# A change to a kernel

A Trainium2 kernel in raw Bass. Each change is traced through the code before it is run; then its result is given, and at the end why.

## The inputs

From the reference program:

~~~python
kernel_name = 'mk_adaln_d1_jaxref_r8_18fe11'
_drawn_inputs = setup_inputs
def setup_inputs(seed: int=0):
    np.random.seed(seed)
    _w = jnp.asarray
    def _L0_attn_setup():
        import jax, jax.numpy as jnp
        import numpy as np
        MAX_DISTANCE = 10
        SCALE = 0.01
        def distance_bias(seq_len):
            idx = jnp.arange(seq_len, dtype=jnp.float32)
            d = jnp.abs(idx[None, :] - idx[:, None])
            return jnp.clip(d, 0.0, MAX_DISTANCE) * SCALE
        key = jax.random.key(seed)
        k1, k2 = jax.random.split(key)
        B, S, D_IN, D_OUT = (8, 256, 128, 128)
        x = jax.random.normal(k1, (B, S, D_IN), dtype=jnp.float32)
        W = jax.random.normal(k2, (D_IN, D_OUT), dtype=jnp.float32) * (1.0 / np.sqrt(D_IN))
        b = jnp.zeros((D_OUT,), dtype=jnp.float32)
        return {'x': x, 'W': W, 'b': b}
    _L0_attn_in = _L0_attn_setup()
    def _L0_ffn_setup():
        import jax, jax.numpy as jnp
        import numpy as np
        DIM = 128
        def _reference_tuple_inner(x, W_r, W_k, W_v, mu_r, mu_k):
            B, T, C = x.shape
            x_prev = jnp.concatenate([jnp.zeros((B, 1, C), x.dtype), x[:, :-1, :]], axis=1)
            xr = mu_r * x + (1.0 - mu_r) * x_prev
            xk = mu_k * x + (1.0 - mu_k) * x_prev
            r = jax.nn.sigmoid(jnp.einsum('btc,dc->btd', xr, W_r))
            k = jnp.einsum('btc,dc->btd', xk, W_k)
            k_act = jnp.square(jax.nn.relu(k))
            out = r * jnp.einsum('btc,dc->btd', k_act, W_v)
            new_state = x[:, -1, :]
            return (out, new_state)
        key = jax.random.key(seed)
        ks = jax.random.split(key, 6)
        B, T, C = (8, 256, DIM)
        x = jax.random.normal(ks[0], (B, T, C), dtype=jnp.float32)
        s = 1.0 / np.sqrt(C)
        W_r = jax.random.uniform(ks[1], (C, C), jnp.float32, -s, s)
        W_k = jax.random.uniform(ks[2], (C, C), jnp.float32, -s, s)
        W_v = jax.random.uniform(ks[3], (C, C), jnp.float32, -s, s)
        mu_r = jax.random.uniform(ks[4], (C,), jnp.float32)
        mu_k = jax.random.uniform(ks[5], (C,), jnp.float32)
        return {'x': x, 'W_r': W_r, 'W_k': W_k, 'W_v': W_v, 'mu_r': mu_r, 'mu_k': mu_k}
    _L0_ffn_in = _L0_ffn_setup()
    _L0_c = _w((lambda *s: np.random.randn(*s).astype(np.float32) * 0.05)(8, 128))
    _L0_wmod = _w((lambda *s: np.random.randn(*s).astype(np.float32) * 0.05)(128, 6 * 128) * 128 ** (-0.5))
    _d = {'L0_attn_x': _L0_attn_in['x'], 'L0_attn_W': _L0_attn_in['W'], 'L0_attn_b': _L0_attn_in['b'], 'L0_ffn_W_r': _L0_ffn_in['W_r'], 'L0_ffn_W_k': _L0_ffn_in['W_k'], 'L0_ffn_W_v': _L0_ffn_in['W_v'], 'L0_ffn_mu_r': _L0_ffn_in['mu_r'], 'L0_ffn_mu_k': _L0_ffn_in['mu_k'], 'L0_c': _L0_c, 'L0_wmod': _L0_wmod}
    _x0 = _d['L0_attn_x']
    _d['L0_attn_x'] = jax.random.normal(jax.random.fold_in(jax.random.key(seed), 1), (8, 512, 128), dtype=_x0.dtype)
    del _x0
    return _d
def setup_inputs(seed=0):
    import zlib
    import numpy as np
    out = dict(_drawn_inputs(seed))
    spreads = {'L0_attn_b': (0.0, 0.308)}
    factors = {'L0_ffn_W_r': 8.0,
     'L0_ffn_W_k': 3.071,
     'L0_ffn_W_v': 2.839,
     'L0_ffn_mu_r': 8.0,
     'L0_ffn_mu_k': 4.788}
    for name, (base, spread) in spreads.items():
        noise = np.random.default_rng([zlib.crc32(name.encode()), seed]).standard_normal(out[name].shape)
        drawn = base * np.exp(spread * noise) if base else spread * noise
        out[name] = jnp.asarray(drawn.astype(out[name].dtype))
    for name, factor in factors.items():
        out[name] = (out[name] * factor).astype(out[name].dtype)
    return out
~~~

## The kernel

This version passes the check below. Lines that stand in the diff are not repeated here, as marked.

~~~python
from contextlib import ExitStack
import concourse.bass as bass
from concourse import mybir
ALU = mybir.AluOpType
ACT = mybir.ActivationFunctionType
F32 = mybir.dt.float32
F32R = mybir.dt.float32r
I32 = mybir.dt.int32
P = 128
EPS = 1e-5
MAX_DISTANCE = 10
# ... lines 12 to 18 stand in the diff
    attn_w: bass.AP,
    attn_b: bass.AP,
    w_r: bass.AP,
    w_k: bass.AP,
    w_v: bass.AP,
    mu_r: bass.AP,
    mu_k: bass.AP,
    cond: bass.AP,
    wmod: bass.AP,
    out: bass.AP,
):
    B, S, D = x.shape
    NT = S // P
    H = S // 2
    WIDE = (2 * NT - 1) * P
    assert D == P and S == NT * P and NT == 4
    with ExitStack() as ctx:
        def sb(name, shape, dt=F32):
            return ctx.enter_context(nc.sbuf_tensor(name, shape, dt))
        def bank(name):
            return ctx.enter_context(nc.psum_tensor(name, [P, 512], F32))
        def sem(name):
            return ctx.enter_context(nc.semaphore(name))
# ... lines 42 to 47 stand in the diff
        neg_half = sb("neg_half", [P, NT])
        wa = sb("wa", [P, D])
        ffn_w = sb("ffn_w", [P, 3, D])
        ffn_wT = sb("ffn_wT", [P, 3, D])
        wrT, wkT, wvT = (ffn_wT[:, n] for n in range(3))
        vecs = sb("vecs", [P, 3])
        b_col, mu_r_col, mu_k_col = (vecs[:, n:n + 1] for n in range(3))
# ... lines 55 to 69 stand in the diff
        xs = sb("xs", [P, B, NT, D])
        ys = sb("ys", [P, B, NT, D])
        st1, mv1, ve1, nm1, rstd1, sh1 = (
            sb(n, [P, NT] + d) for n, d in (("st1", [6]), ("mv1", [2]), ("ve1", []), ("nm1", []),
                                            ("rstd1", []), ("sh1", [])))
        st2, mv2, ve2, nm2, rstd2, sh2 = (
            sb(n, [P, NT] + d) for n, d in (("st2", [6]), ("mv2", [2]), ("ve2", []), ("nm2", []),
                                            ("rstd2", []), ("sh2", [])))
        xn = sb("xn", [P, NT, D])
        hT = sb("hT", [P, S])
        fT = sb("fT", [P, S])
        fT_hi = sb("fT_hi", [P, S], F32R)
        fT_lo = sb("fT_lo", [P, S], F32R)
        ftok = sb("ftok", [P, NT, D + 1])
        mx = sb("mx", [P, NT])
        nmx = sb("nmx", [P, NT, 2], F32R)
        nmx_row = sb("nmx_row", [2, S], F32R)
        pT = sb("pT", [P, NT, S])
        rl = sb("rl", [P, NT])
        xn2 = sb("xn2", [P, NT, D])
        h2T = sb("h2T", [P, S + 1])
        dT = sb("dT", [P, S])
        xkT = sb("xkT", [P, S])
        xrT = sb("xrT", [P, S])
        krT = sb("krT", [P, S])
        kaT = sb("kaT", [P, S])
        wv_g = sb("wv_g", [P, D])
        th_r = sb("th_r", [P, S])
        gv = sb("gv", [P, S])
        E = [bank(f"scores{i}") for i in range(NT)]
        O = [bank(f"pv{i}") for i in range(2)]
# ... lines 101 to 115 stand in the diff
        pe_ftok, dve_ftok, pe_scores, dve_max, dve_nmx_hi, dve_nmx, pe_nmx, act_nmx = (
            sem(n) for n in ("pe_ftok", "dve_ftok", "pe_scores", "dve_max", "dve_nmx_hi", "dve_nmx",
# ... lines 118 to 125 stand in the diff
            sem(n) for n in ("pe_k", "act_relu", "act_ka", "pool_wv", "pe_r", "act_tanh", "pe_v",
                             "dve_gv", "pool_y", "dve_y", "stored"))
        def blk(j):
            return slice(j * P, (j + 1) * P)
        def blocks(h):
            return range(2 * h, 2 * h + 2)
        def half(h):
            return slice(h * H, (h + 1) * H)
        def at_least(eng, s, value):
            if value > 0:
                eng.wait_ge(s, value)
        LAST = B - 1
# ... lines 138 to 143 stand in the diff
            def tokens(dram, b, js):
# ... lines 145 to 150 stand in the diff
            for n, dram in enumerate((w_r, w_k, w_v)):
# ... lines 152 to 162 stand in the diff
                sp.wait_ge(pool_y, b + 1)
                sp.dma_start(tokens(out, b, range(NT)), ys[:, b]).then_inc(stored, 16)
            for h in range(2):
                sp.wait_ge(dve_y, h + 1)
                sp.dma_start(tokens(out, LAST, blocks(h)), ys[:, LAST, 2 * h:2 * h + 2]).then_inc(stored, 16)
            sp.wait_ge(stored, 16 * (B + 1))
        @block.gpsimd
        def _(pool):
            pool.memset(ident[:], 0.0).then_inc(pool_ident, 1)
            pool.wait_ge(pool_ident, 1)
# ... lines 173 to 197 stand in the diff
                pool.wait_ge(dve_gv, b + 1)
# ... lines 199 to 215 stand in the diff
                    pool.wait_ge(act_fT_hi, t + 3)
                    pool.wait_ge(pe_scores, NT * (t + 1))
                    pool.tensor_tensor(fT_lo[:], fT[:], fT_hi[:].bitcast(F32), ALU.subtract).then_inc(pool_fT_lo, 1)
                if t == LAST:
                    gated_wv(LAST - 1)
                if 0 <= t:
                    rstd2_of(t)
            gated_wv(LAST)
            add_mix(LAST - 1)
# ... lines 225 to 231 stand in the diff
                                         bias=sh[:, j:j + 1])
                ins.then_inc(done, 1)
            def modulate(dst, src, b, m, done):
                act.activation(dst, src, ACT.Identity, scale=modT[:, b, m + 1:m + 2],
                               bias=modT[:, b, m:m + 1]).then_inc(done, 1)
            def f_parts(dst, hi, src):
                act.activation(dst, src, ACT.Identity, bias=b_col).then_inc(act_fT, 1)
                act.activation(hi, src, ACT.Identity, bias=b_col).then_inc(act_fT_hi, 1)
            def exp(t, i):
                act.wait_ge(pe_shift, NT * t + i + 1)
                act.activation(pT[:, i], E[i][:], ACT.Exp).then_inc(act_exp, 1)
            def squared_relu(n, cols, src):
                act.wait_ge(pe_k, n + 1)
                act.activation(krT[:, cols], src, ACT.Relu).then_inc(act_relu, 1)
                act.wait_ge(act_relu, n + 1)
                at_least(act, pe_v, min(n, LAST))
                act.activation(kaT[:, cols], krT[:, cols], ACT.Square).then_inc(act_ka, 1)
            def tanh(n, cols, src):
                act.wait_ge(pe_r, n + 1)
                at_least(act, dve_gv, min(n, LAST))
# ... lines 252 to 271 stand in the diff
                if is_mixed(t - 2):
                    tanh(t - 2, slice(0, S), C[:])
                if 0 <= t:
                    act.wait_ge(pe_nmx, t + 1)
                    act.copy(nmx_row[:], O[0][0:2, :]).then_inc(act_nmx, 1)
                if 0 < t + 1 < B:
                    act.wait_ge(pe_xnT, t + 3)
                    act.wait_ge(pe_fT, t + 2)
                    modulate(hT[:], O[1][:], t + 1, 0, act_hT)
                if 0 <= t:
                    at_least(act, pe_pv, 2 * t)
                    exp(t, 0)
                    exp(t, 1)
                if is_mixed(t - 1):
                    act.wait_ge(pe_h2T, t)
                    at_least(act, dve_xr, t - 1)
                    modulate(h2T[:, 1:S + 1], C[:], t - 1, 2, act_h2T)
                if 0 <= t:
                    exp(t, 2)
                    exp(t, 3)
                if 0 < t + 1 < B:
                    act.wait_ge(pe_fT, t + 3)
                    act.wait_ge(pe_ftok, t + 1)
                    if t == 0:
                        act.wait_ge(dve_fT_lo0, 2)
# ... lines 297 to 321 stand in the diff
        @block.vector
        def _(dve):
# ... lines 324 to 329 stand in the diff
            def stats(b, js, st, mv, s_st, s_mv, seen):
                for j in js:
                    dve.bn_stats(st[:, j], xs[:, b, j]).then_inc(s_st, 1)
                for n, j in enumerate(js):
                    dve.wait_ge(s_st, seen + n + 1)
# ... lines 335 to 350 stand in the diff
                nxt = slice(prev.start + 1, prev.stop + 1)
                dve.tensor_tensor(dT[:, cols], h2T[:, nxt], h2T[:, prev], ALU.subtract).then_inc(dve_d, 1)
                dve.wait_ge(dve_d, n + 1)
                at_least(dve, pe_k, min(n, LAST))
                dve.scalar_tensor_tensor(xkT[:, cols], dT[:, cols], mu_k_col, h2T[:, prev], ALU.mult,
                                         ALU.add).then_inc(dve_xk, 1)
                at_least(dve, pe_r, min(n, LAST))
                dve.scalar_tensor_tensor(xrT[:, cols], dT[:, cols], mu_r_col, h2T[:, prev], ALU.mult,
                                         ALU.add).then_inc(dve_xr, 1)
            def gated_v(n, cols, src):
                dve.wait_ge(pe_v, n + 1)
# ... lines 362 to 395 stand in the diff
                    at_least(dve, dve_nmx, t)
                    if t == 0:
                        dve.wait_ge(dve_bias, 1)
                    for i in range(NT):
                        dve.wait_ge(pe_scores, NT * t + i + 1)
                        dve.tensor_tensor_reduce(E[i][:], E[i][:], bias[:, (NT - 1 - i) * P:(NT - 1 - i) * P + S],
                                                 1.0, LOWEST, ALU.add, ALU.max, mx[:, i:i + 1]).then_inc(dve_max, 1)
                    dve.wait_ge(dve_max, NT * (t + 1))
                    at_least(dve, pe_nmx, t)
                    dve.tensor_scalar(nmx[:, :, 0], mx[:], -1.0, None, ALU.mult).then_inc(dve_nmx_hi, 1)
                    dve.wait_ge(dve_nmx_hi, t + 1)
# ... lines 407 to 412 stand in the diff
                    dve.tensor_tensor(ftok[:, :, 0:D], A[:].rearrange("p (j d) -> p j d", j=NT),
                                      gates[:, t, 0:1].to_broadcast([P, NT, D]), ALU.mult).then_inc(dve_ftok, 1)
                if 1 < t + 2 < B:
                    stats1(t + 2)
                if is_mixed(t - 2):
                    gated_v(t - 2, slice(0, S), C[:])
                if is_mixed(t - 1):
                    mixed_tokens(t - 1, slice(0, S), slice(0, S))
                if 0 <= t:
                    at_least(dve, dve_x1, NT * t)
                    at_least(dve, pool_ve2, 4 * t)
                    at_least(dve, dve_mv2, 2 * t)
                    for h in range(2):
                        ob = O[h][:, 0:2 * (D + 1)].rearrange("p (j d) -> p j d", j=2)
                        dve.wait_ge(pe_pv, 2 * t + h + 1)
                        dve.reciprocal(rl[:, 2 * h:2 * h + 2], ob[:, :, D]).then_inc(dve_rl, 1)
                        dve.wait_ge(dve_rl, 2 * t + h + 1)
                        for j in range(2):
                            n = 2 * h + j
                            dve.scalar_tensor_tensor(xs[:, t, n], ob[:, j, 0:D], rl[:, n:n + 1], xs[:, t, n],
# ... lines 433 to 441 stand in the diff
                dve.tensor_tensor(ys[:, LAST, 2 * h:2 * h + 2], xs[:, LAST, 2 * h:2 * h + 2],
                                  gv[:, half(h)].rearrange("p (j d) -> p j d", j=2), ALU.add).then_inc(dve_y, 1)
        @block.tensor
# ... lines 445 to 451 stand in the diff
                        mm = pe.transpose(dst(j), lhsT(j), rhs)
                    else:
                        mm = pe.matmul(dst(j), lhsT(j), rhs, start=True, stop=True)
                mm.then_inc(done, 1)
            pe.wait_ge(pool_ident, 2)
# ... lines 457 to 492 stand in the diff
                    each_block(range(NT), lambda j: C[:, blk(j)], lambda j: xrT[:, blk(j)], wrT, pe_r)
                if 0 <= t:
                    each_block(range(NT), lambda j: A[:, blk(j)], lambda j: fT[:, blk(j)], ident[:], pe_ftok, True)
                    pe.wait_ge(dve_nmx, t + 1)
                    at_least(pe, dve_x1, NT * t)
# ... lines 498 to 504 stand in the diff
                    pe.wait_ge(act_ka, t - 1)
                    pe.wait_ge(pool_wv, t - 1)
                    each_block(range(NT), lambda j: C[:, blk(j)], lambda j: kaT[:, blk(j)], wv_g[:], pe_v)
                if 0 <= t:
                    pe.wait_ge(act_nmx, t + 1)
                    for i in range(NT):
                        pe.matmul(E[i][:], ones_r[:], nmx_row[:], start=False, stop=True,
                                  skip_group_check=True).then_inc(pe_shift, 1)
                if is_mixed(t - 1):
                    pe.wait_ge(act_xn2, 2 * t)
                    at_least(pe, dve_gv, t - 1)
                    if t == 1:
                        pe.wait_ge(act_wT, 1)
                    each_block(range(NT), lambda j: C[:, blk(j)], lambda j: xn2[:, j], ident[:], pe_h2T, True)
                if 0 < t + 1 < B:
                    pe.wait_ge(act_hT, t + 3)
                    pe.wait_ge(dve_ftok, t + 1)
                    pe.matmul(A[:], wa[:], hT[:], start=True, stop=True).then_inc(pe_fT, 1)
                if 0 <= t:
                    pe.wait_ge(dve_ftok, t + 1)
                    for h in range(2):
                        for k in range(NT):
                            if h == 0:
                                pe.wait_ge(act_exp, NT * t + k + 1)
                            for j in range(2):
                                mm = pe.matmul(O[h][:, j * (D + 1):(j + 1) * (D + 1)], pT[:, k, blk(2 * h + j)],
                                               ftok[:, k], start=(k == 0 and j == 0), stop=(k == NT - 1),
                                               skip_group_check=True)
                        mm.then_inc(pe_pv, 1)
# ... lines 534 to 542 stand in the diff
                pe.matmul(E[2 + h][:, 0:H], wkT, xkT[:, half(h)], start=True, stop=True).then_inc(pe_k, 1)
            def last_r(h):
                pe.wait_ge(dve_xr, LAST + h + 1)
                pe.wait_ge(act_h2T, LAST + h + 1)
                each_block(blocks(h), lambda j: E[h][:, blk(j % 2)], lambda j: xrT[:, blk(j)], wrT, pe_r)
            def last_v(h):
                pe.wait_ge(act_ka, LAST + h + 1)
# ... lines 550 to 562 stand in the diff
            last_k(1)
            last_v(0)
            last_r(1)
            last_v(1)
_INS = ["L0_attn_x", "L0_attn_W", "L0_attn_b", "L0_ffn_W_r", "L0_ffn_W_k", "L0_ffn_W_v", "L0_ffn_mu_r",
        "L0_ffn_mu_k", "L0_c", "L0_wmod"]
_OUTS = [((8, 512, 128), "float32")]
def kernel(**inputs):
    import numpy as _np
    import concourse.bacc as _bacc
    from concourse import mybir as _mybir
    from concourse.bass_utils import run_bass_kernel_spmd as _run
    nc = _bacc.Bacc("TRN2", target_bir_lowering=False, num_devices=1)
    arrays, args = {}, []
    for name in _INS:
        a = _np.ascontiguousarray(inputs[name])
        arrays[f"in_{name}_dram"] = a
        args.append(nc.dram_tensor(f"in_{name}_dram", a.shape, _mybir.dt.from_np(a.dtype), kind="ExternalInput").ap())
    for i, (shape, dtype) in enumerate(_OUTS):
        dt = _mybir.dt.from_np(_np.dtype(dtype))
        args.append(nc.dram_tensor(f"out_{i}_dram", shape, dt, kind="ExternalOutput").ap())
    adaln_attention_channelmix_kernel(nc, *args)
    r = _run(nc, [arrays], core_ids=[0])
    return r.results[0]["out_0_dram"]
~~~

## The check

Each version is built for the chip and then run in the instruction-level simulator with its race detector on. The run must end, and the outputs must be finite and agree with the reference within bounds. A version can fail by a data race, a semaphore race, a deadlock, NaN or inf, wrong values, a read of memory that it has not written, or a refusal by the build. The simulator fills memory that was never written with NaN and refuses most reads of bytes that still belong to an earlier tile. The race detector takes semaphore waits and drains, with what follows from them, as order. Queue order serves between TensorE's matmuls and transposes, except in the row-tile case below; on another engine it does not order a compute instruction's write after an earlier compute instruction's read, whatever the distance. It also counts as data races, when nothing orders them, two engines on one PSUM bank and 32-partition quadrant, reads included; two matmuls from different row tiles of one tiling mode into one bank and quadrant; and two Pool instructions in which different Q7 cores both read or both write the same 16 partitions, the cores being counted from each operand's start partition. A wait on an engine's compute instruction covers its earlier compute instructions. Most reads of SBUF or PSUM bytes last written under another tensor's name are refused, padding included.

## Change 1, to the kernel above

~~~diff
--- before.py
+++ after.py
@@ -12,7 +12,7 @@
 SCALE = 0.01
 GATE_MIN = 0.25
 LOWEST = -3.0e38
-WARM = (5, 4, 4)
+WARM = (3, 0, 0)
 def adaln_attention_channelmix_kernel(
     nc: bass.Bass,
     x: bass.AP,
@@ -42,6 +42,7 @@
         ident = sb("ident", [P, P])
         ident_r = sb("ident_r", [P, P], F32R)
         ones_r = sb("ones_r", [2, P], F32R)
+        one_row = sb("one_row", [1, P])
         offs = sb("offs", [P, WIDE], I32)
         absd = sb("absd", [P, WIDE])
         bias = sb("bias", [P, WIDE])
@@ -55,15 +56,11 @@
         c_sb = sb("c_sb", [B, D])
         wm = sb("wm", [P, 6 * D])
         th_c = sb("th_c", [P, B])
-        cT = sb("cT", [P, B])
         silu2 = sb("silu2", [P, B])
         silu = sb("silu", [P, B])
         modT = sb("modT", [P, B, 4])
-        gate_raw = sb("gate_raw", [B, 2, D])
-        gate_two = sb("gate_two", [B, 2, D])
-        gate_sign = sb("gate_sign", [B, 2, D])
+        half_sign = sb("half_sign", [B, 2, D])
         gate_abs = sb("gate_abs", [B, 2, D])
-        gate_half = sb("gate_half", [B, D])
         gate = sb("gate", [B, 2, D])
         gates = sb("gates", [P, B, 2, D])
         gate_dram = nc.dram_tensor("gate_dram", (B, 2 * D), F32).ap()
@@ -101,15 +98,17 @@
         A = bank("bank_a")
         C = bank("bank_c")
         x0_in = [sem(f"x0_in{h}") for h in range(2)]
-        x1_in, x2_in, x_rest_in, c_in, wmod_in, wa_in, w_in = (
-            sem(n) for n in ("x1_in", "x2_in", "x_rest_in", "c_in", "wmod_in", "wa_in", "w_in"))
+        x1_in, x2_in, x_rest_in, c_in, wmod_a_in, wmod_in, wa_in, w_in = (
+            sem(n) for n in ("x1_in", "x2_in", "x_rest_in", "c_in", "wmod_a_in", "wmod_in", "wa_in", "w_in"))
         pool_ident, pool_offs, act_absd, dve_const, dve_bias = (
             sem(n) for n in ("pool_ident", "pool_offs", "act_absd", "dve_const", "dve_bias"))
-        pe_cT, act_cT, dve_silu, pe_mod, dve_mod, pe_gate, dve_gate, gate_out, gates_in, pe_wT, act_wT = (
-            sem(n) for n in ("pe_cT", "act_cT", "dve_silu", "pe_mod", "dve_mod", "pe_gate", "dve_gate",
-                             "gate_out", "gates_in", "pe_wT", "act_wT"))
-        dve_st1, dve_mv1, pool_ve1, pool_rstd1, pool_sh1 = (
-            sem(n) for n in ("dve_st1", "dve_mv1", "pool_ve1", "pool_rstd1", "pool_sh1"))
+        pe_cT, act_cT, dve_silu, pe_mod, dve_mod, pe_wT, act_wT = (
+            sem(n) for n in ("pe_cT", "act_cT", "dve_silu", "pe_mod", "dve_mod", "pe_wT", "act_wT"))
+        pe_gate, act_gate_abs, dve_half_sign, dve_gate, pe_gate0, act_gate0, gate_out, gates_in = (
+            sem(n) for n in ("pe_gate", "act_gate_abs", "dve_half_sign", "dve_gate", "pe_gate0", "act_gate0",
+                             "gate_out", "gates_in"))
+        dve_st1, dve_mv1, dve_xn0, pool_ve1, pool_rstd1, pool_sh1 = (
+            sem(n) for n in ("dve_st1", "dve_mv1", "dve_xn0", "pool_ve1", "pool_rstd1", "pool_sh1"))
         act_xn, pe_xnT, act_hT, pe_fT, act_fT, act_fT_hi, pool_fT_lo, dve_fT_lo0 = (
             sem(n) for n in ("act_xn", "pe_xnT", "act_hT", "pe_fT", "act_fT", "act_fT_hi", "pool_fT_lo",
                              "dve_fT_lo0"))
@@ -118,8 +117,8 @@
                              "pe_nmx", "act_nmx"))
         pe_shift, act_exp, pe_pv, dve_rl, dve_x1 = (
             sem(n) for n in ("pe_shift", "act_exp", "pe_pv", "dve_rl", "dve_x1"))
-        dve_st2, dve_mv2, pool_ve2, pool_rstd2, pool_sh2 = (
-            sem(n) for n in ("dve_st2", "dve_mv2", "pool_ve2", "pool_rstd2", "pool_sh2"))
+        dve_st2, dve_mv2, dve_last_xn2, pool_ve2, pool_rstd2, pool_sh2 = (
+            sem(n) for n in ("dve_st2", "dve_mv2", "dve_last_xn2", "pool_ve2", "pool_rstd2", "pool_sh2"))
         act_xn2, pe_h2T, act_h2T, dve_d, dve_xk, dve_xr = (
             sem(n) for n in ("act_xn2", "pe_h2T", "act_h2T", "dve_d", "dve_xk", "dve_xr"))
         pe_k, act_relu, act_ka, pool_wv, pe_r, act_tanh, pe_v, dve_gv, pool_y, dve_y, stored = (
@@ -138,6 +137,8 @@
         STEPS = range(-1, B)
         def is_mixed(b):
             return 0 <= b < LAST
+        def k_bank(b):
+            return C if b < LAST - 1 else A
         block = ctx.enter_context(nc.Block())
         @block.sync
         def _(sp):
@@ -145,6 +146,8 @@
                 return dram[b].rearrange("(j p) d -> p j d", p=P)[:, js.start:js.stop]
             for h in range(2):
                 sp.dma_start(xs[:, 0, 2 * h:2 * h + 2], tokens(x, 0, blocks(h))).then_inc(x0_in[h], 16)
+            sp.dma_start(wm[:, 0:2 * D], wmod[:, 0:2 * D]).then_inc(wmod_a_in, 16)
+            sp.dma_start(wm[:, 2 * D:], wmod[:, 2 * D:]).then_inc(wmod_in, 16)
             sp.dma_start(wa[:], attn_w).then_inc(wa_in, 16)
             for n, v in enumerate((attn_b, mu_r, mu_k)):
                 sp.dma_start(vecs[:, n:n + 1], v.rearrange("(p a) -> p a", a=1)).then_inc(wa_in, 16)
@@ -152,11 +155,12 @@
                 sp.dma_start(ffn_w[:, n], dram).then_inc(w_in, 16)
             sp.dma_start(xs[:, 1], tokens(x, 1, range(NT))).then_inc(x1_in, 16)
             sp.dma_start(xs[:, 2], tokens(x, 2, range(NT))).then_inc(x2_in, 16)
-            sp.wait_ge(dve_gate, 6)
+            sp.wait_ge(dve_gate, 2)
             sp.dma_start(gate_dram, gate[:].rearrange("b g d -> b (g d)")).then_inc(gate_out, 16)
             sp.wait_ge(gate_out, 16)
-            sp.dma_start(gates[:].rearrange("p b g d -> p (b g d)"),
-                         gate_dram.rearrange("(a b) n -> a (b n)", a=1).to_broadcast([P, 2 * B * D])).then_inc(gates_in, 16)
+            sp.dma_start(gates[:, 1:].rearrange("p b g d -> p (b g d)"),
+                         gate_dram[1:].rearrange("(a b) n -> a (b n)", a=1).to_broadcast(
+                             [P, 2 * (B - 1) * D])).then_inc(gates_in, 16)
             for b in range(3, B):
                 sp.dma_start(xs[:, b], tokens(x, b, range(NT))).then_inc(x_rest_in, 16)
             for b in range(LAST):
@@ -173,25 +177,40 @@
             pool.affine_select(out=ident[:], in_=ident[:], compare_op=ALU.not_equal, fill=1.0,
                                base=0, pattern=[[-1, P]], channel_multiplier=1).then_inc(pool_ident, 1)
             pool.iota(offs[:], pattern=[[1, WIDE]], base=-(NT - 1) * P, channel_multiplier=-1).then_inc(pool_offs, 1)
-            def rstd(js, n, mv, ve, nm, rs, sh, s_mv, s_ve, s_rstd, s_sh):
+            def rstd_only(js, n, mv, ve, rs, s_mv, s_ve, ve_seen, s_rstd):
+                js = slice(js.start, js.stop)
+                pool.wait_ge(s_mv, n + 1)
+                pool.tensor_scalar(ve[:, js], mv[:, js, 1], EPS, 1.0, ALU.add, ALU.mult).then_inc(s_ve, 1)
+                pool.wait_ge(s_ve, ve_seen + 1)
+                pool.tensor_tensor(rs[:, js], ve[:, js], neg_half[:, js], ALU.pow).then_inc(s_rstd, 1)
+            def rstd(js, n, mv, ve, nm, rs, sh, s_mv, s_ve, ve_seen, s_rstd, s_sh):
                 js = slice(js.start, js.stop)
                 pool.wait_ge(s_mv, n + 1)
                 pool.tensor_scalar(ve[:, js], mv[:, js, 1], EPS, 1.0, ALU.add, ALU.mult).then_inc(s_ve, 1)
                 pool.tensor_scalar(nm[:, js], mv[:, js, 0], -1.0, 0.0, ALU.mult, ALU.add).then_inc(s_ve, 1)
-                pool.wait_ge(s_ve, 2 * n + 2)
+                pool.wait_ge(s_ve, ve_seen + 2)
                 pool.tensor_tensor(rs[:, js], ve[:, js], neg_half[:, js], ALU.pow).then_inc(s_rstd, 1)
                 pool.wait_ge(s_rstd, n + 1)
                 pool.tensor_tensor(sh[:, js], nm[:, js], rs[:, js], ALU.mult).then_inc(s_sh, 1)
-            def rstd1_of(js, n):
-                rstd(js, n, mv1, ve1, nm1, rstd1, sh1, dve_mv1, pool_ve1, pool_rstd1, pool_sh1)
+            def rstd1_of(b):
+                if b == 0:
+                    for h in range(2):
+                        rstd_only(blocks(h), h, mv1, ve1, rstd1, dve_mv1, pool_ve1, h, pool_rstd1)
+                else:
+                    rstd(range(NT), b + 1, mv1, ve1, nm1, rstd1, sh1, dve_mv1, pool_ve1, 2 * b, pool_rstd1, pool_sh1)
             def rstd2_of(b):
                 at_least(pool, act_xn2, 2 * b)
-                for h in range(2):
-                    rstd(blocks(h), 2 * b + h, mv2, ve2, nm2, rstd2, sh2, dve_mv2, pool_ve2, pool_rstd2, pool_sh2)
+                for n in (2 * b, 2 * b + 1):
+                    if b < LAST:
+                        rstd(blocks(n % 2), n, mv2, ve2, nm2, rstd2, sh2, dve_mv2, pool_ve2, 2 * n, pool_rstd2, pool_sh2)
+                    else:
+                        rstd_only(blocks(n % 2), n, mv2, ve2, rstd2, dve_mv2, pool_ve2, 2 * LAST + n, pool_rstd2)
             def gated_wv(b):
                 if b == 0:
+                    pool.wait_ge(act_gate0, 1)
+                    pool.wait_ge(act_wT, 1)
+                if b == 1:
                     pool.wait_ge(gates_in, 16)
-                    pool.wait_ge(act_wT, 1)
                 at_least(pool, pe_v, b)
                 pool.tensor_tensor(wv_g[:], wvT, gates[:, b, 1], ALU.mult).then_inc(pool_wv, 1)
             def add_mix(b):
@@ -199,17 +218,15 @@
                 pool.tensor_tensor(ys[:, b], xs[:, b], gv[:].rearrange("p (j d) -> p j d", j=NT),
                                    ALU.add).then_inc(pool_y, 1)
             pool.wait_ge(dve_const, 2)
-            for h in range(2):
-                rstd1_of(blocks(h), h)
+            rstd1_of(0)
             for t in STEPS:
                 if is_mixed(t - 2):
                     gated_wv(t - 2)
                 if t + 2 < B:
-                    if t + 2 > 1:
-                        pool.wait_ge(act_xn, t + 3)
-                    else:
-                        pool.wait_ge(act_xn, 2)
-                    rstd1_of(range(NT), t + 3)
+                    if t + 2 == 1:
+                        pool.wait_ge(dve_xn0, 2)
+                    at_least(pool, act_xn, t + 1)
+                    rstd1_of(t + 2)
                 if is_mixed(t - 2):
                     add_mix(t - 2)
                 if 0 < t + 1 < B:
@@ -225,7 +242,6 @@
         @block.scalar
         def _(act):
             act.dma_start(c_sb[:], cond).then_inc(c_in, 16)
-            act.dma_start(wm[:], wmod).then_inc(wmod_in, 16)
             def normalize(dst, b, js, rs, sh, done):
                 for j in js:
                     ins = act.activation(dst[:, j], xs[:, b, j], ACT.Identity, scale=rs[:, j:j + 1],
@@ -252,20 +268,23 @@
                 act.activation(th_r[:, cols], src, ACT.Tanh, scale=0.5).then_inc(act_tanh, 1)
             act.wait_ge(pe_cT, 1)
             act.activation(th_c[:], A[:, 0:B], ACT.Tanh, scale=0.5).then_inc(act_cT, 1)
-            act.copy(cT[:], A[:, 0:B]).then_inc(act_cT, 1)
             act.wait_ge(pool_offs, 1)
             act.activation(absd[:], offs[:], ACT.Abs).then_inc(act_absd, 1)
-            for h in range(2):
-                act.wait_ge(pool_sh1, h + 1)
-                normalize(xn, 0, blocks(h), rstd1, sh1, act_xn)
             act.wait_ge(dve_mod, 1)
             for h in range(2):
                 act.wait_ge(pe_xnT, h + 1)
                 modulate(hT[:, half(h)], E[h][:, 0:H], 0, 0, act_hT)
+            act.wait_ge(pe_gate, 1)
+            act.activation(gate_abs[:, 0], O[0][0:B, 0:D], ACT.Abs, scale=2.0).then_inc(act_gate_abs, 1)
+            act.activation(gate_abs[:, 1], O[0][0:B, D:2 * D], ACT.Abs).then_inc(act_gate_abs, 1)
             act.wait_ge(wa_in, 64)
             for h in range(2):
                 act.wait_ge(pe_fT, h + 1)
-                f_parts(fT[:, half(h)], fT_hi[:, half(h)], E[2 + h][:, 0:H])
+                act.activation(fT_hi[:, half(h)], E[2 + h][:, 0:H], ACT.Identity, bias=b_col).then_inc(act_fT_hi, 1)
+            for h in range(2):
+                act.activation(fT[:, half(h)], E[2 + h][:, 0:H], ACT.Identity, bias=b_col).then_inc(act_fT, 1)
+            act.wait_ge(pe_gate0, 1)
+            act.copy(gates[:, 0].rearrange("p g d -> p (g d)"), O[1][:, 2 * D:4 * D]).then_inc(act_gate0, 1)
             act.wait_ge(pe_wT, 1)
             act.copy(ffn_wT[:], C[:, 0:3 * P].rearrange("p (n d) -> p n d", n=3)).then_inc(act_wT, 1)
             for t in STEPS:
@@ -297,25 +316,21 @@
                     at_least(act, pool_fT_lo, t)
                     f_parts(fT[:], fT_hi[:], A[:])
                 if t + 2 < B:
-                    act.wait_ge(pool_sh1, t + 4)
+                    act.wait_ge(pool_sh1, t + 2)
                     act.wait_ge(pe_xnT, t + 3)
                     normalize(xn, t + 2, range(NT), rstd1, sh1, act_xn)
                 if is_mixed(t - 1):
-                    squared_relu(t - 1, slice(0, S), C[:])
+                    squared_relu(t - 1, slice(0, S), k_bank(t - 1)[:])
                 if 0 <= t < LAST:
                     at_least(act, pe_h2T, t)
                     for h in range(2):
                         act.wait_ge(pool_sh2, 2 * t + h + 1)
                         normalize(xn2, t, blocks(h), rstd2, sh2, act_xn2)
-            act.wait_ge(pe_h2T, LAST)
             act.wait_ge(dve_xr, LAST)
-            for h in range(2):
-                act.wait_ge(pool_sh2, 2 * LAST + h + 1)
-                normalize(xn2, LAST, blocks(h), rstd2, sh2, act_xn2)
+            tanh(LAST - 1, slice(0, S), C[:])
+            for h in range(2):
                 act.wait_ge(pe_h2T, LAST + h + 1)
                 modulate(h2T[:, 1 + h * H:1 + (h + 1) * H], E[h][:, 0:H], LAST, 2, act_h2T)
-                if h == 0:
-                    tanh(LAST - 1, slice(0, S), C[:])
             for h in range(2):
                 squared_relu(LAST + h, half(h), E[2 + h][:, 0:H])
                 tanh(LAST + h, half(h), E[h][:, 0:H])
@@ -324,6 +339,7 @@
             dve.memset(neg_half[:], -0.5).then_inc(dve_const, 1)
             dve.memset(h2T[:, 0:1], 0.0).then_inc(dve_const, 1)
             dve.memset(ones_r[:].bitcast(F32), 1.0).then_inc(dve_const, 1)
+            dve.memset(one_row[:], 1.0).then_inc(dve_const, 1)
             dve.memset(ftok[:, :, D:D + 1], 1.0).then_inc(dve_const, 1)
             dve.wait_ge(pool_ident, 2)
             dve.tensor_copy(ident_r[:], ident[:]).then_inc(dve_const, 1)
@@ -335,16 +351,17 @@
                     ins = dve.bn_aggr(mv[:, j], st[:, j])
                 ins.then_inc(s_mv, 1)
             def stats1(b):
-                if b == 0:
-                    for h in range(2):
-                        dve.wait_ge(x0_in[h], 16)
-                        stats(0, blocks(h), st1, mv1, dve_st1, dve_mv1, 2 * h)
-                    return
                 if b <= 3:
                     dve.wait_ge((x1_in, x2_in, x_rest_in)[b - 1], 16 if b < 3 else 16 * (B - 3))
-                dve.wait_ge(pool_ve1, 2 * b + 2)
+                dve.wait_ge(pool_ve1, 2 * b)
                 dve.wait_ge(dve_mv1, b + 1)
                 stats(b, range(NT), st1, mv1, dve_st1, dve_mv1, NT * b)
+            def normalize(dst, b, h, mv, rs, s_rstd, n, done):
+                dve.wait_ge(s_rstd, n + 1)
+                for j in blocks(h):
+                    ins = dve.tensor_scalar(dst[:, j], xs[:, b, j], mv[:, j, 0:1], rs[:, j:j + 1],
+                                            ALU.subtract, ALU.mult)
+                ins.then_inc(done, 1)
             def mixed_tokens(n, cols, prev):
                 dve.wait_ge(act_h2T, n + 1)
                 at_least(dve, dve_xr, n)
@@ -362,34 +379,37 @@
                 dve.wait_ge(act_tanh, n + 1)
                 at_least(dve, pool_y, min(n, LAST))
                 dve.scalar_tensor_tensor(gv[:, cols], th_r[:, cols], 1.0, src, ALU.add, ALU.mult).then_inc(dve_gv, 1)
-            stats1(0)
-            dve.wait_ge(act_cT, 2)
-            dve.scalar_tensor_tensor(silu2[:], th_c[:], 1.0, cT[:], ALU.add, ALU.mult).then_inc(dve_silu, 1)
+            dve.wait_ge(x0_in[0], 16)
+            stats(0, blocks(0), st1, mv1, dve_st1, dve_mv1, 0)
+            dve.wait_ge(act_cT, 1)
+            dve.scalar_tensor_tensor(silu2[:], th_c[:], 1.0, A[:, 0:B], ALU.add, ALU.mult).then_inc(dve_silu, 1)
             dve.wait_ge(dve_silu, 1)
             dve.tensor_scalar(silu[:], silu2[:], 0.5, None, ALU.mult).then_inc(dve_silu, 1)
+            dve.wait_ge(x0_in[1], 16)
+            stats(0, blocks(1), st1, mv1, dve_st1, dve_mv1, 2)
+            normalize(xn, 0, 0, mv1, rstd1, pool_rstd1, 0, dve_xn0)
+            md = O[1][:, 0:4 * B].rearrange("p (m b) -> p b m", m=4)
+            def modulation(m):
+                dve.wait_ge(pe_mod, m // 2 + 1)
+                dve.tensor_copy(modT[:, :, m:m + 1], md[:, :, m:m + 1])
+                dve.tensor_scalar(modT[:, :, m + 1:m + 2], md[:, :, m + 1:m + 2], 1.0, None, ALU.add).then_inc(dve_mod, 1)
+            modulation(0)
+            normalize(xn, 0, 1, mv1, rstd1, pool_rstd1, 1, dve_xn0)
             dve.wait_ge(act_absd, 1)
             dve.tensor_scalar(bias[:], absd[:], float(MAX_DISTANCE), SCALE, ALU.min, ALU.mult).then_inc(dve_bias, 1)
-            dve.wait_ge(pe_mod, 1)
-            md = O[1][:, 0:4 * B].rearrange("p (m b) -> p b m", m=4)
-            dve.tensor_copy(modT[:, :, 0:4:2], md[:, :, 0:4:2])
-            dve.tensor_scalar(modT[:, :, 1:4:2], md[:, :, 1:4:2], 1.0, None, ALU.add).then_inc(dve_mod, 1)
             dve.wait_ge(pe_gate, 1)
-            dve.tensor_copy(gate_raw[:], O[0][0:B, 0:2 * D].rearrange("b (g d) -> b g d", g=2)).then_inc(dve_gate, 1)
-            dve.wait_ge(dve_gate, 1)
-            dve.tensor_scalar(gate_two[:], gate_raw[:], 0.0, 2.0, ALU.is_ge, ALU.mult).then_inc(dve_gate, 1)
-            dve.wait_ge(dve_gate, 2)
-            dve.tensor_scalar(gate_sign[:], gate_two[:], -1.0, None, ALU.add).then_inc(dve_gate, 1)
-            dve.wait_ge(dve_gate, 3)
-            dve.tensor_tensor(gate_abs[:], gate_raw[:], gate_sign[:], ALU.mult).then_inc(dve_gate, 1)
-            dve.wait_ge(dve_gate, 4)
-            dve.tensor_scalar(gate_half[:], gate_abs[:, 1], GATE_MIN, 0.5, ALU.max, ALU.mult).then_inc(dve_gate, 1)
-            dve.scalar_tensor_tensor(gate[:, 0], gate_abs[:, 0], GATE_MIN, gate_sign[:, 0], ALU.max, ALU.mult)
-            dve.wait_ge(dve_gate, 5)
-            dve.tensor_tensor(gate[:, 1], gate_half[:], gate_sign[:, 1], ALU.mult).then_inc(dve_gate, 1)
+            dve.tensor_scalar(half_sign[:], O[0][0:B, 0:2 * D].rearrange("b (g d) -> b g d", g=2), 0.0, 0.5,
+                              ALU.is_ge, ALU.subtract).then_inc(dve_half_sign, 1)
+            dve.wait_ge(dve_half_sign, 1)
+            for g in range(2):
+                dve.wait_ge(act_gate_abs, g + 1)
+                dve.scalar_tensor_tensor(gate[:, g], gate_abs[:, g], (2.0, 1.0)[g] * GATE_MIN, half_sign[:, g],
+                                         ALU.max, ALU.mult).then_inc(dve_gate, 1)
             for h in range(2):
                 dve.wait_ge(act_fT_hi, h + 1)
-                dve.tensor_tensor(fT_lo[:, half(h)], fT[:, half(h)], fT_hi[:, half(h)].bitcast(F32),
-                                  ALU.subtract).then_inc(dve_fT_lo0, 1)
+                dve.scalar_tensor_tensor(fT_lo[:, half(h)], E[2 + h][:, 0:H], b_col, fT_hi[:, half(h)].bitcast(F32),
+                                         ALU.add, ALU.subtract).then_inc(dve_fT_lo0, 1)
+            modulation(2)
             stats1(1)
             for t in STEPS:
                 if 0 <= t:
@@ -407,6 +427,8 @@
                     dve.scalar_tensor_tensor(nmx[:, :, 1], mx[:], -1.0, nmx[:, :, 0].bitcast(F32), ALU.mult,
                                              ALU.subtract).then_inc(dve_nmx, 1)
                     if t == 0:
+                        dve.wait_ge(act_gate0, 1)
+                    if t == 1:
                         dve.wait_ge(gates_in, 16)
                     dve.wait_ge(pe_ftok, t + 1)
                     at_least(dve, pe_pv, 2 * t)
@@ -433,9 +455,11 @@
                                                      ALU.mult, ALU.add).then_inc(dve_x1, 1)
                         dve.wait_ge(dve_x1, NT * t + 2 * h + 2)
                         stats(t, blocks(h), st2, mv2, dve_st2, dve_mv2, NT * t + 2 * h)
-            mixed_tokens(LAST, half(0), half(0))
-            gated_v(LAST - 1, slice(0, S), C[:])
-            mixed_tokens(LAST + 1, half(1), half(1))
+            for h in range(2):
+                normalize(xn2, LAST, h, mv2, rstd2, pool_rstd2, 2 * LAST + h, dve_last_xn2)
+            gated_v(LAST - 1, slice(0, S), A[:])
+            for h in range(2):
+                mixed_tokens(LAST + h, half(h), half(h))
             for h in range(2):
                 gated_v(LAST + h, half(h), E[2 + h][:, 0:H])
                 dve.wait_ge(dve_gv, LAST + h + 1)
@@ -445,7 +469,7 @@
         def _(pe):
             def keep_warm(n):
                 for _ in range(n):
-                    pe.matmul(A[:, 0:P], ident[:], ident[:], start=True, stop=True)
+                    pe.matmul(C[:, 0:P], ident[:], ident[:], start=True, stop=True)
             def each_block(js, dst, lhsT, rhs, done, transposed=False):
                 for j in js:
                     if transposed:
@@ -457,36 +481,48 @@
             keep_warm(WARM[0])
             pe.wait_ge(c_in, 16)
             pe.transpose(A[:, 0:B], c_sb[:], ident[0:B, 0:B]).then_inc(pe_cT, 1)
-            pe.wait_ge(act_cT, 2)
             keep_warm(WARM[1])
+            wm6 = wm[:].rearrange("p (m d) -> p m d", m=6)
+            def modulation(n, ms):
+                for m in ms:
+                    mm = pe.matmul(O[1][:, n * B:(n + 1) * B], wm6[:, m], silu[:], start=True, stop=True)
+                    n += 1
+                mm.then_inc(pe_mod, 1)
             pe.wait_ge(dve_silu, 2)
+            pe.wait_ge(wmod_a_in, 16)
+            modulation(0, (0, 1))
+            pe.wait_ge(dve_xn0, 1)
+            each_block(blocks(0), lambda j: E[0][:, blk(j)], lambda j: xn[:, j], ident[:], pe_xnT, True)
             pe.wait_ge(wmod_in, 16)
-            wm6 = wm[:].rearrange("p (m d) -> p m d", m=6)
-            for n, m in enumerate((0, 1, 3, 4)):
-                mm = pe.matmul(O[1][:, n * B:(n + 1) * B], wm6[:, m], silu[:], start=True, stop=True)
-            mm.then_inc(pe_mod, 1)
-            for h in range(2):
-                pe.wait_ge(act_xn, h + 1)
-                each_block(blocks(h), lambda j: E[h][:, blk(j % 2)], lambda j: xn[:, j], ident[:], pe_xnT, True)
             pe.matmul(O[0][0:B, 0:2 * D].rearrange("b (g d) -> b g d", g=2), silu[:], wm6[:, 2:6:3],
                       start=True, stop=True).then_inc(pe_gate, 1)
+            pe.wait_ge(dve_xn0, 2)
+            each_block(blocks(1), lambda j: E[1][:, blk(j % 2)], lambda j: xn[:, j], ident[:], pe_xnT, True)
+            pe.wait_ge(wa_in, 64)
+            for h in range(2):
+                pe.wait_ge(act_hT, h + 1)
+                pe.matmul(E[2 + h][:, 0:H], wa[:], hT[:, half(h)], start=True, stop=True).then_inc(pe_fT, 1)
+            modulation(2, (3, 4))
+            pe.wait_ge(dve_gate, 2)
+            pe.matmul(O[1][:, 2 * D:4 * D], one_row[:], gate[0:1].rearrange("b g d -> b (g d)"), start=True,
+                      stop=True).then_inc(pe_gate0, 1)
             pe.wait_ge(w_in, 48)
             each_block(range(3), lambda n: C[:, blk(n)], lambda n: ffn_w[:, n], ident[:], pe_wT, True)
-            pe.wait_ge(wa_in, 64)
-            for h in range(2):
-                pe.wait_ge(act_hT, h + 1)
-                pe.matmul(E[2 + h][:, 0:H], wa[:], hT[:, half(h)], start=True, stop=True).then_inc(pe_fT, 1)
             keep_warm(WARM[2])
             for t in STEPS:
                 if 0 <= t:
-                    if t == 0:
-                        pe.wait_ge(dve_fT_lo0, 2)
-                    at_least(pe, pool_fT_lo, t)
+                    pe.wait_ge(act_fT_hi, t + 2)
                     for i in range(NT):
                         at_least(pe, act_exp, NT * (t - 1) + i + 1)
-                        pe.matmul(E[i][:], fT_lo[:, blk(i)], fT_hi[:], start=True, stop=False)
-                        pe.matmul(E[i][:], fT_hi[:, blk(i)], fT_lo[:], start=False, stop=False)
-                        pe.matmul(E[i][:], fT_hi[:, blk(i)], fT_hi[:], start=False, stop=True).then_inc(pe_scores, 1)
+                        if t == 0 and i == 2:
+                            pe.wait_ge(act_fT, 2)
+                        pe.matmul(E[i][:], fT_hi[:, blk(i)], fT_hi[:], start=True, stop=False)
+                        if i == 0:
+                            if t == 0:
+                                pe.wait_ge(dve_fT_lo0, 2)
+                            at_least(pe, pool_fT_lo, t)
+                        pe.matmul(E[i][:], fT_lo[:, blk(i)], fT_hi[:], start=False, stop=False)
+                        pe.matmul(E[i][:], fT_hi[:, blk(i)], fT_lo[:], start=False, stop=True).then_inc(pe_scores, 1)
                 if is_mixed(t - 2):
                     pe.wait_ge(dve_xr, t - 1)
                     pe.wait_ge(act_relu, t - 1)
@@ -498,7 +534,7 @@
                     each_block(range(NT), lambda j: O[0][0:2, blk(j)].bitcast(F32R), lambda j: nmx[:, j],
                                ident_r[:], pe_nmx, True)
                 if 0 < t + 1 < B:
-                    pe.wait_ge(act_xn, t + 3)
+                    pe.wait_ge(act_xn, t + 1)
                     each_block(range(NT), lambda j: O[1][:, blk(j)], lambda j: xn[:, j], ident[:], pe_xnT, True)
                 if is_mixed(t - 2):
                     pe.wait_ge(act_tanh, t - 1)
@@ -534,9 +570,9 @@
                 if is_mixed(t - 1):
                     pe.wait_ge(dve_xk, t)
                     pe.wait_ge(act_h2T, t)
-                    pe.matmul(C[:], wkT, xkT[:], start=True, stop=True).then_inc(pe_k, 1)
+                    pe.matmul(k_bank(t - 1)[:], wkT, xkT[:], start=True, stop=True).then_inc(pe_k, 1)
             def last_h2T(h):
-                pe.wait_ge(act_xn2, 2 * LAST + h + 1)
+                pe.wait_ge(dve_last_xn2, h + 1)
                 each_block(blocks(h), lambda j: E[h][:, blk(j % 2)], lambda j: xn2[:, j], ident[:], pe_h2T, True)
             def last_k(h):
                 pe.wait_ge(dve_xk, LAST + h + 1)
@@ -550,13 +586,11 @@
                 pe.wait_ge(pool_wv, LAST + 1)
                 each_block(blocks(h), lambda j: E[2 + h][:, blk(j % 2)], lambda j: kaT[:, blk(j)], wv_g[:], pe_v)
             pe.wait_ge(dve_xr, LAST)
-            pe.wait_ge(act_relu, LAST)
             each_block(range(NT), lambda j: C[:, blk(j)], lambda j: xrT[:, blk(j)], wrT, pe_r)
-            last_h2T(0)
-            pe.wait_ge(act_tanh, LAST)
             pe.wait_ge(act_ka, LAST)
             pe.wait_ge(pool_wv, LAST)
-            each_block(range(NT), lambda j: C[:, blk(j)], lambda j: kaT[:, blk(j)], wv_g[:], pe_v)
+            each_block(range(NT), lambda j: A[:, blk(j)], lambda j: kaT[:, blk(j)], wv_g[:], pe_v)
+            last_h2T(0)
             last_h2T(1)
             last_k(0)
             last_r(0)
~~~

### Trace

1. Hunks in order.
- `WARM` becomes (3, 0, 0); warm-up matmuls move from `A` to `C`.
- New `one_row`, `half_sign`; `cT` and the `gate_raw` family go.
- New semaphores: `wmod_a_in`, `act_gate_abs`, `dve_half_sign`, `pe_gate0`, `act_gate0`, `dve_xn0`, `dve_last_xn2`.
- `k_bank(b)`: `A` for b = 6, else `C`.
- SP: `wm` loads in two DMAs; `dve_gate` wait 2; broadcast fills only `gates[:, 1:]`.
- Pool: `rstd_only`, a `ve_seen` argument, new waits in `gated_wv` and in the loop.
- ACT: two `Abs` reads of `O[0]`; `fT_hi`, then `fT`, from `E[2+h]`; `gates[:, 0]` from `O[1]`; shifted `pool_sh1` count; tail reordered.
- DVE: `one_row` memset; `normalize` for batches 0 and LAST; `silu2` reads `A`; `half_sign` reads `O[0]`; `fT_lo` reads `E[2+h]`; `modulation(m)` split.
- PE: prologue reordered, `gate0` matmul into `O[1]`, score matmuls reordered, tail uses `A`.

2. Bank `A`, `silu2`. ACT reads `A[:, 0:B]` and increments `act_cT`; DVE reads it after `dve.wait_ge(act_cT, 1)`. PE no longer warms into `A`. The next PE write of `A` comes in the loop, behind `pe.wait_ge(dve_silu, 2)`. One PSUM tensor input only, so the operand is legal. Closed.

3. Bank `O[0]`, the gate. PE writes `O[0][0:B, 0:2 * D]` with `.then_inc(pe_gate, 1)`.
- ACT: `act.wait_ge(pe_gate, 1)`, then `act.activation(gate_abs[:, 0], O[0][0:B, 0:D], ACT.Abs, scale=2.0)` and the second `Abs` on `O[0][0:B, D:2 * D]`.
- DVE: `dve.wait_ge(pe_gate, 1)`, then `dve.tensor_scalar(half_sign[:], O[0][0:B, 0:2 * D]...)`.
Both read partitions 0 to 7 of one bank, quadrant 0. Does any wait order the two engines' reads?

4. What DVE has seen of ACT before the `half_sign` instruction: `act_cT` ≥ 1 and `act_absd` ≥ 1, both earlier than the `Abs` reads. Through PE: `pe_gate` follows PE's waits on `pool_ident`, `c_in`, `dve_silu`, `wmod_a_in`, `dve_xn0` ≥ 1 and `wmod_in`, none from ACT's gate reads. `dve.wait_ge(act_gate_abs, g + 1)` stands after `half_sign` and after `dve.wait_ge(dve_half_sign, 1)`, so it does not order that read.

5. What ACT has seen of DVE before the `Abs` reads: `dve_mod` ≥ 1, from `modulation(0)`; `pe_xnT` ≥ 2, which follows `pe.wait_ge(dve_xn0, 2)`, from the second `normalize`. DVE's order is `modulation(0)`, `normalize(xn, 0, 1, ...)`, `bias`, then `half_sign`. Both observed points precede `half_sign`, and ACT never waits on `dve_half_sign`. The Trainium skill, "PSUM — Partial Sum Buffer", states that a ScalarE read and a VectorE read of one bank and quadrant collide, reads against reads included. The check counts that pair as a data race. The pair is unordered on every schedule.

6. Banks `E[2]`, `E[3]`. ACT issues `fT_hi` h = 0 (reads `E[2]`), `fT_hi` h = 1 (`E[3]`), then `fT` h = 0 (`E[2]`), `fT` h = 1 (`E[3]`). DVE waits `act_fT_hi` ≥ h + 1 and reads `E[2 + h][:, 0:H]` for `fT_lo`. For h = 0 that wait covers only ACT's first read. ACT's third instruction reads `E[2]` again with no wait on `dve_fT_lo0`, and DVE has no wait on `act_fT` there. This is a second ACT/DVE pair on one bank, all four quadrants, later than step 5.

7. Bank `O[1]`. `modulation(2, (3, 4))` on PE increments `pe_mod` to 2, and DVE's `modulation(2)` reads `O[1][:, 16:32]` after it. PE then waits `dve_gate` ≥ 2 and writes `O[1][:, 2 * D:4 * D]`. In DVE's order the `dve_gate` increments precede `modulation(2)`, so the `gate0` matmul is not ordered against that read. ACT's copy after `pe_gate0` is likewise unordered against it. Same bank, different columns: a third conflict. The earlier PE write at `modulation(2, ...)` against DVE's `modulation(0)` read is closed by `dve_xn0` ≥ 2, which follows it on DVE.

8. `pool_ve1` counts. Batch 0: two `rstd_only` calls, one increment each, waits `h + 1` = 1, 2; total 2. Batch 1: `ve_seen` = 2, two increments, wait 4. Batch b ends at 2b + 2. `stats1(b)` waits 2b: b = 1 waits 2, met. `stats1(1)` rewrites `mv1`, which DVE's `normalize` read as a scalar; the wait on `act_fT_hi` leads back through `pe_fT`, `act_hT`, `pe_xnT` 2 and `dve_xn0` 2, so that overwrite is ordered. `pool_sh1` now starts at batch 1: t = −1 waits 1, t = 5 waits 7, and seven increments occur. `act_xn`: batch t + 1 gives value t + 1, matching `pe.wait_ge(act_xn, t + 1)`.

9. `pool_ve2` counts in the last batch. Batches 0 to 6 give 4 increments each, 28 in total, in line with `at_least(dve, pool_ve2, 4 * t)` at t = 7. For b = LAST = 7, n is 14 and 15, and `ve_seen` = `2 * LAST + n` = 28 and 29. The waits are 29 and 30; the increments reach 29 and 30. `pool_rstd2` reaches 15, 16, and DVE's `normalize` waits `2 * LAST + h + 1` = 15, 16. No hang here.

10. Gate values. Old `gate[:, 0]` = max(|g|, 0.25)·sign; new = max(2|g|, 0.5)·(±0.5), equal. Old `gate[:, 1]` = 0.5·max(|g|, 0.25)·sign; new = max(|g|, 0.25)·(±0.5), equal. `dve_gate` totals 2, as SP and PE wait. `one_row` is the fourth memset, covered by PE's wait on later DVE instructions. `gates[:, 0]` is written by ACT and read behind `act_gate0` on DVE and Pool; `gates[:, 1:]` behind `gates_in`.

11. Tail. `A` for batch 6's k: written at t = 7 after `pe.wait_ge(dve_ftok, t + 1)`, which covers DVE's read of `A`. The v matmuls into `A` wait `act_ka` ≥ 7, covering the relu read. `C` is last read by the h2T modulate, covered by `dve_xr` ≥ 7. DVE's `gated_v(6)` needs `pe_v` 7, issued before `last_h2T(0)`, so there is no cycle. The extra `dve_const` increment shifts any wait above 3 on it.

12. Weighing. The counts in steps 8 and 9 agree, the values in step 10 match, and no printed operand breaks an engine rule. Three unordered same-bank accesses remain, all in the prologue and all fixed by the wait structure rather than by timing. The first met should be ACT's `Abs` reads against DVE's `half_sign` read of `O[0]`, then `E[2]`/`E[3]` and `O[1]`. The forecast is a data race of the PSUM bank kind.

Verdict before the run: it fails with a data race (chance of passing: 3 in 100).

### Result

The version failed with a data race.

~~~text
PsumBankConflict: PSUM bank conflict (core 0): Activation READ(pv0) and the earlier DVE READ(pv0) both use PSUM bank 4, partitions 0-31, and nothing orders them: the earlier instruction is DVE instruction #24 and engine Activation is only synchronized with DVE instructions through #22.
Prior Instruction I-725 : DVE TensorScalarPtr wait:S[pe_gate]>=1 out=[dt.float32@half_sign_set:[[256, 8], [1, 256]]] in=[dt.float32@pv0_set:[[512, 8], [1, 256]], 0, 0.5] op0=AluOpType.is_ge reverse0=False op1=AluOpType.subtract reverse1=False apply_transpose=False is_tensor_scalar_addr=False is_scalar_tensor_tensor=False is_tensor_tensor_scan=False negate_second_output=False  update:S[dve_half_sign]++1
Current Instruction I-345 : ACT Activation wait:S[pe_gate]>=1 out=[dt.float32@gate_abs_set:[[256, 8], [1, 128]]] in=[dt.float32@pv0_set:[[512, 8], [1, 128]], 0, 2, 0] func=ActivationFunctionType.Abs  update:S[act_gate_abs]++1
~~~

## Why change 1 failed

Another version passed the same check. Against the failing version:

~~~diff
--- before.py
+++ after.py
@@ -274,7 +274,7 @@
             for h in range(2):
                 act.wait_ge(pe_xnT, h + 1)
                 modulate(hT[:, half(h)], E[h][:, 0:H], 0, 0, act_hT)
-            act.wait_ge(pe_gate, 1)
+            act.wait_ge(dve_half_sign, 1)
             act.activation(gate_abs[:, 0], O[0][0:B, 0:D], ACT.Abs, scale=2.0).then_inc(act_gate_abs, 1)
             act.activation(gate_abs[:, 1], O[0][0:B, D:2 * D], ACT.Abs).then_inc(act_gate_abs, 1)
             act.wait_ge(wa_in, 64)
@@ -282,9 +282,10 @@
                 act.wait_ge(pe_fT, h + 1)
                 act.activation(fT_hi[:, half(h)], E[2 + h][:, 0:H], ACT.Identity, bias=b_col).then_inc(act_fT_hi, 1)
             for h in range(2):
+                act.wait_ge(dve_fT_lo0, h + 1)
                 act.activation(fT[:, half(h)], E[2 + h][:, 0:H], ACT.Identity, bias=b_col).then_inc(act_fT, 1)
             act.wait_ge(pe_gate0, 1)
-            act.copy(gates[:, 0].rearrange("p g d -> p (g d)"), O[1][:, 2 * D:4 * D]).then_inc(act_gate0, 1)
+            act.copy(gates[:, 0].rearrange("p g d -> p (g d)"), O[0][:, 2 * D:4 * D]).then_inc(act_gate0, 1)
             act.wait_ge(pe_wT, 1)
             act.copy(ffn_wT[:], C[:, 0:3 * P].rearrange("p (n d) -> p n d", n=3)).then_inc(act_wT, 1)
             for t in STEPS:
@@ -502,9 +503,10 @@
             for h in range(2):
                 pe.wait_ge(act_hT, h + 1)
                 pe.matmul(E[2 + h][:, 0:H], wa[:], hT[:, half(h)], start=True, stop=True).then_inc(pe_fT, 1)
+            pe.wait_ge(dve_mod, 1)
             modulation(2, (3, 4))
             pe.wait_ge(dve_gate, 2)
-            pe.matmul(O[1][:, 2 * D:4 * D], one_row[:], gate[0:1].rearrange("b g d -> b (g d)"), start=True,
+            pe.matmul(O[0][:, 2 * D:4 * D], one_row[:], gate[0:1].rearrange("b g d -> b (g d)"), start=True,
                       stop=True).then_inc(pe_gate0, 1)
             pe.wait_ge(w_in, 48)
             each_block(range(3), lambda n: C[:, blk(n)], lambda n: ffn_w[:, n], ident[:], pe_wT, True)
@@ -529,6 +531,8 @@
                     each_block(range(NT), lambda j: C[:, blk(j)], lambda j: xrT[:, blk(j)], wrT, pe_r)
                 if 0 <= t:
                     each_block(range(NT), lambda j: A[:, blk(j)], lambda j: fT[:, blk(j)], ident[:], pe_ftok, True)
+                    if t == 0:
+                        pe.wait_ge(act_gate0, 1)
                     pe.wait_ge(dve_nmx, t + 1)
                     at_least(pe, dve_x1, NT * t)
                     each_block(range(NT), lambda j: O[0][0:2, blk(j)].bitcast(F32R), lambda j: nmx[:, j],
~~~

The message names `pv0`, which is `O[0]`. After the gate matmul increments `pe_gate`, DVE runs `dve.tensor_scalar(half_sign[:], O[0][0:B, 0:2 * D]...)` (I-725) and ACT runs `act.activation(gate_abs[:, 0], O[0][0:B, 0:D], ACT.Abs, scale=2.0)` (I-345). Each waits only on `pe_gate` ≥ 1. ACT's latest knowledge of DVE comes through `pe_xnT` ≥ 2 and `dve_xn0` ≥ 2, likely instruction #22. The `bias` instruction follows, then `half_sign` as #24. DVE waits on `act_gate_abs` only after its own read.

The rule comes from the Trainium skill, "PSUM — Partial Sum Buffer": two engines on one bank and quadrant collide, reads against reads included. The message agrees. The same page reports status 1004 and wrong read data when such reads overlap, so a chip would be harmed whenever they coincide (not run). In the original kernel DVE alone read the gate matmul's result, into `gate_raw`.

The repair `act.wait_ge(dve_half_sign, 1)` is a cure: DVE's read follows `pe_gate`, and ACT's reads follow DVE's. The passing version also lacks the trace's other two faults. `act.wait_ge(dve_fT_lo0, h + 1)` orders the `E[2 + h]` reads. The `pe_gate0` matmul and its copy move to `O[0]`, with `pe.wait_ge(act_gate0, 1)` guarding the `nmx` transposes. No message shows those two conflicts (not run).

The trace in hindsight. The forecast was right. Steps 3 to 5 decided it and named the reported pair; the message confirms ACT's synchronization stops short of `half_sign`. The counts of steps 8 and 9 recount correctly (2b + 2; 28, 29, 30; 15, 16). The run stopped at this race, so it does not confirm steps 6 and 7, though the passing version repairs both places. That version keeps the counts, gate arithmetic and extra `dve_const` increment, which settles steps 8 to 11 for the simulator. Step 11 named no `dve_const` wait; the only one, `pool.wait_ge(dve_const, 2)`, is not above 3. Step 10's cover for `one_row` named no wait; `pe.wait_ge(dve_silu, 2)` supplies it.

To carry over. When a change splits the evacuation of one PSUM bank and quadrant between ScalarE and VectorE, check that something orders one reader after the other, such as a wait on its semaphore or a chain of waits that leads back to it. A shared wait on the matmul orders each reader after TensorE but not against each other, even for reads of disjoint columns.
